# A change to a kernel

A Trainium2 kernel in raw Bass. Each change is traced through the code before it is run; then its result is given, and at the end why.

## The inputs

From the reference program:

~~~python
kernel_name = 'mk_gnn_resnorm_d4_gnn_r32_8fe7c4'
~~~

The reference program's inputs, by name, type and shape:

~~~text
x: float32 [64, 768]
src: int32 [2112]
dst: int32 [2112]
edge_type_3: int32 [2112]
edge_type_8: int32 [2112]
L0_gnn_query_embs: float32 [8, 64, 768]
L0_gnn_W_rel1: float32 [3, 768, 768]
L0_gnn_W_root1: float32 [768, 768]
L0_gnn_b1: float32 [768]
L0_gnn_W_rel2: float32 [3, 768, 768]
L0_gnn_W_root2: float32 [768, 768]
L0_gnn_b2: float32 [768]
L0_gnn_Wg: float32 [768, 1536]
L0_gnn_bg: float32 [768]
L0_gnn_Wq: float32 [768, 1536]
L0_gnn_bq: float32 [768]
L1_gnn_W1: float32 [768, 768]
L1_gnn_b1: float32 [768]
L1_gnn_W2: float32 [768, 768]
L1_gnn_b2: float32 [768]
L2_gnn_W1: float32 [768, 768]
L2_gnn_att_src1: float32 [768]
L2_gnn_att_dst1: float32 [768]
L2_gnn_b1: float32 [768]
L2_gnn_W2: float32 [768, 768]
L2_gnn_att_src2: float32 [768]
L2_gnn_att_dst2: float32 [768]
L2_gnn_b2: float32 [768]
L3_gnn_W1: float32 [8, 768, 768]
L3_gnn_root1: float32 [768, 768]
L3_gnn_b1: float32 [768]
L3_gnn_W2: float32 [8, 768, 768]
L3_gnn_root2: float32 [768, 768]
L3_gnn_b2: float32 [768]
~~~

## The kernel

This version passes the check below. Parts that the changes do not touch are left out, as marked.

~~~python
from contextlib import ExitStack
import concourse.bass as bass
import numpy as np
from concourse import mybir
F32 = mybir.dt.float32
BF16 = mybir.dt.bfloat16
I32 = mybir.dt.int32
ALU = mybir.AluOpType
ACT = mybir.ActivationFunctionType
AX = mybir.AxisListType
P = 128
N = 64
D = 768
HD = D // 2
KC = D // P
E = 2112
EP = 96
ET = E // EP
# ... lines 19 to 21 left out
EPS = 1e-5
SLOPE = 0.2
R3, R8 = 3, 8
MAT = KC * D
FAR = 1e30
NAMES = (["rel1_0", "rel1_1", "rel1_2", "root1", "rel2_0", "rel2_1", "rel2_2", "root2",
          "Wg_h", "Wg_q", "Wq_h", "Wq_q", "gcn1", "gcn2", "gat1", "gat2"]
         + [f"r8a_{r}" for r in range(R8)] + ["r8a_root"] + [f"r8b_{r}" for r in range(R8)] + ["r8b_root"])
LOADS = (["Q", "Wg_q", "rel1_0", "rel1_1", "rel1_2", "root1", "Wg_h", "Wq_h", "Wq_q",
          "rel2_0", "rel2_1", "rel2_2", "root2", "Wg_h", "Wq_h", "Wq_q", "gcn1", "gcn2", "gat1", "gat2",
          ] + [f"r8a_{r}" for r in range(R8)] + ["r8a_root"] + [f"r8b_{r}" for r in range(R8)] + ["r8b_root"])
FIRST_SLOTS = 5
ALL_SLOTS = 8
WIDE_FROM = LOADS.index("gat2")
BIAS = ["L0_b1", "L0_b2", "L0_bq", "L1_b1", "L1_b2", "L2_b1", "L2_b2", "L3_b1", "L3_b2", "L0_bg"]
C_EYE = 0
C_SUM = C_EYE + N
# ... lines 39 to 46 stand in the diff
S_GATHER = S_SEL + Q_TILES * P
G_WIDTH = P + 2 * NB
S_END = S_GATHER + 4 * G_WIDTH
BF16_ONE = 0x3F80
def constants():
    c = np.zeros((P, C_END), np.float32)
    p = np.arange(P)
    same = (p[:, None] % N == p[None, :] % N).astype(np.float32)
    c[:, C_EYE:C_EYE + N] = same[:, :N]
    c[:N, C_SUM + N - 2] = 1
    c[N:, C_SUM + N - 1] = 1
# ... lines 58 to 64 stand in the diff
    one = np.uint16(BF16_ONE)
    p = np.arange(P)
    s[:, S_EYE:S_EYE + P][p[:, None] % N == p[None, :] % N] = one
    for k in range(Q_TILES):
        for i in range(2):
            col = S_SEL + k * P + i * N
            s[np.arange(N), col + np.arange(N)] = one
# ... lines 72 to 85 left out
def ring():
    slots, held, uses, out = [], {}, {}, []
    for i in range(len(LOADS)):
        if i < WIDE_FROM:
            s = i % FIRST_SLOTS
        elif i < WIDE_FROM + ALL_SLOTS - FIRST_SLOTS:
            s = FIRST_SLOTS + i - WIDE_FROM
        else:
            s = slots[i - ALL_SLOTS]
        slots.append(s)
        uses[s] = uses.get(s, 0) + (i >= 2)
        out.append((s, uses[s], held.get(s)))
# ... lines 98 to 104 stand in the diff
        def sb(name, shape, dt=F32):
            return ctx.enter_context(nc.sbuf_tensor(name, shape, dt))
        def sem(name):
            return ctx.enter_context(nc.semaphore(name))
        def sems(what, names):
            return {n: sem(f"{what}_{n}") for n in names}
        ps_t = ctx.enter_context(nc.psum_tensor("ps_t", [P, 2, 512], F32))
        ps_xa = ctx.enter_context(nc.psum_tensor("ps_xa", [P, 2, 512], F32))
        ps_x, ps_acc = ps_xa[:, 0, :], ps_xa[:, 1, :]
        ps_g = ctx.enter_context(nc.psum_tensor("ps_g", [P, 4, 512], F32))
        ps_qi = ps_t[:, :, 0:HD // 2]
        ps_s = ps_t[:, 1, :]
# ... lines 117 to 124 stand in the diff
        q_rows = flat[:, 0:B * D].rearrange("p (b f) -> p b f", b=B)
        qparts = flat[:, B * D:2 * B * D].bitcast(BF16)
        qg_hm = qparts[:, 0:B * D].rearrange("p (b f) -> p b f", b=B)
        lows = qparts[:, B * D:2 * B * D].rearrange("p (b f) -> p b f", b=B)
        work = sb("work", [P, 6144])
        y_s = work[:, 0:4 * HD].rearrange("p (s h f) -> p s h f", s=2, h=2)
        att_s = work[:, 3072:3072 + 2 * D].rearrange("p (t f) -> p t f", t=2)
        prod = work[:, 3072 + 2 * D:3072 + 4 * D].rearrange("p (t f) -> p t f", t=2)
        hot8 = work[:, 0:ET * R8 * N // 2].bitcast(BF16).rearrange("p (t k) -> p t k", t=ET)
        hot3 = flat[:, 0:ET * R3 * N // 2].bitcast(BF16).rearrange("p (t k) -> p t k", t=ET)
        att_rows = sb("att_rows", [P, 4, HD])
        hot_src = att_rows[:, :, :].rearrange("p a b -> p (a b)")[:, 0:ET * P // 2].bitcast(BF16).rearrange("p (t k) -> p t k", t=ET)
        cst = sb("cst", [P, C_END])
        cst16 = sb("cst16", [P, S_END], mybir.dt.uint16)
        bias_sel = sb("bias_sel", [len(BIAS), len(BIAS) * N])
        bias_rows = sb("bias_rows", [len(BIAS), D])
        after3 = ET * R3 * N // 2
        iota = flat[0:EP, after3:after3 + R8 * N]
        iota_i = flat[0:EP, after3 + R8 * N:after3 + 2 * R8 * N].bitcast(I32)
        edges_i = sb("edges_i", [EP, 4, ET], I32)
        edges_f = sb("edges_f", [EP, 4, ET])
        keys = sb("keys", [EP, 2, ET])
        a3 = sb("a3", [P, 3, N])
        a8 = sb("a8", [P, R8 * N])
        cnt8 = work[:, ET * R8 * N // 2:ET * R8 * N // 2 + R8 * N]
        c_sd = sb("c_sd", [P, 2, N])
        c_ds = sb("c_ds", [P, N])
        far = sb("far", [P, N])
        mask = sb("mask", [P, N])
# ... lines 154 to 160 stand in the diff
        parts = flat[:, 2 * B * D:2 * B * D + 2 * HD].bitcast(BF16)
        high = parts[:, 0:2 * HD].rearrange("p (t f) -> p t f", t=2)
        mid, low = parts[:, 2 * HD:3 * HD], parts[:, 3 * HD:4 * HD]
        th = x_low
        qi = sb("qi", [P, HD])
        alpha = xs["b"]
        xt = sb("xt", [P, KC * N])
        qit = sb("qit", [P, KC * N])
        stat = sb("stat", [P, 6])
        mv = sb("mv", [P, 2])
        st = sb("st", [P, 8])
        a_part = sb("a_part", [P, 2])
        diag = sb("diag", [P, N])
        e_t = sb("e_t", [P, 5, N])
# ... lines 175 to 180 stand in the diff
        bits = cst16[:, :].bitcast(BF16)
        eye_b = bits[:, S_EYE:S_EYE + P]
        def sel(k):
            return bits[0:N + 32, S_SEL + k * P:S_SEL + (k + 1) * P]
# ... lines 185 to 187 left out
        def last_of(name):
            return {"hg_g1": 7, "al_g1": 9, "hg_g2": 14, "al_g2": 16, "gcn1": 17, "gcn2": 18, "gat1": 19, "gat2": 20}[name]
        first_load = {"rgcn1": 2, "rgcn2": 9, "r8a": 20, "r8b": 20 + R8 + 1}
# ... lines 191 to 196 left out
        def qi_quarter(h, group, part):
            q = 2 * h + part
            r = h * N + 32 * group
            return qi[r:r + 32, part * HD // 2:(part + 1) * HD // 2], ps_qi[32 * q:32 * q + 32, group, :]
        const_in, edges_in, x_in, bias_in, att_in = (sem(n) for n in ("const_in", "edges_in", "x_in", "bias_in", "att_in"))
        query_in, out_done = sem("query_in"), sem("out_done")
        loaded = [sem(f"loaded_{s}") for s in range(ALL_SLOTS)]
        used = sem("weights_used")
        vec = sem("vec_chain")
        hot3_ready, hot8_ready = sem("hot3_ready"), sem("hot8_ready")
        counts3, counts8 = sem("counts3"), sem("counts8")
        a3_copied, a8_copied = sem("a3_copied"), sem("a8_copied")
        cnt3_ps, cnt8_ps, a3_ready, a8_ready = (sem(n) for n in ("cnt3_ps", "cnt8_ps", "a3_ready", "a8_ready"))
        csd_ready, cds_ps, deg_ready = sem("csd_ready"), sem("cds_ps"), sem("deg_ready")
        q_in, wgq_in = [sem(f"q_in_{k}") for k in range(B // 2)], [sem(f"wgq_in_{h}") for h in range(2)]
# ... lines 212 to 230 stand in the diff
        parts_ready, logits_ps, exp_in, exp_done, alpha_ready, alphat_ps, alphat_ready, mix_done = (
            sems(n, gats) for n in ("parts_ready", "logits_ps", "exp_in", "exp_done", "alpha_ready", "alphat_ps", "alphat_ready", "mix_done"))
        result = sem("result")
        block = ctx.enter_context(nc.Block())
        @block.sync
        def _(sp):
            sp.dma_start(edges_i[:, :, :], edges).then_inc(edges_in, 16)
            def load(i):
                s, _, before = RING[i]
                if before is not None:
                    sp.wait_ge(used, before + 1)
                sp.dma_start(slot(i), weights[NAMES.index(LOADS[i])]).then_inc(loaded[s], 16)
            wq, wq_from = (a.rearrange("p (c n) -> p c n", c=KC) for a in (slot(1), weights[NAMES.index("Wg_q")]))
            for k in range(B // 2):
# ... lines 245 to 249 left out
                if k == 0:
                    sp.dma_start(cst[:, :], consts).then_inc(const_in, 16)
# ... lines 252 to 254 left out
            for h in range(2):
                sp.dma_start(xs["in"][h * N:(h + 1) * N, :], x[:, h * HD:(h + 1) * HD]).then_inc(x_in, 16)
# ... lines 257 to 263 left out
            for k in range(4):
                for h in range(2):
                    sp.dma_start(att_rows[h * N:(h + 1) * N, k, :],
                                 att[k:k + 1, h * HD:(h + 1) * HD].to_broadcast([N, HD])).then_inc(att_in, 16)
            for i in range(FIRST_SLOTS, len(LOADS)):
                if i == WIDE_FROM:
                    sp.wait_ge(tile_red["g2"], TILES)
                load(i)
            sp.wait_ge(result, 1)
            for h in range(2):
                sp.dma_start(out[:, h * HD:(h + 1) * HD], xs["y"][h * N:(h + 1) * N, :]).then_inc(out_done, 16)
            sp.wait_ge(out_done, 32)
        @block.gpsimd
        def _(pool):
            nc.gpsimd.iota(iota_i, [[1, R8 * N]], base=0, channel_multiplier=0).then_inc(iota_made, 1)
            nc.gpsimd.memset(power[:, :], -0.5).then_inc(power_set, 1)
            pool.wait_ge(power_set, 1)
# ... lines 281 to 286 stand in the diff
            nc.gpsimd.tensor_tensor(dinv_row[:, :], dinv_row[:, :], power[:, :], ALU.pow).then_inc(dinv_ready, 1)
            pool.wait_ge(dinv_ready, 2)
            for n in range(4):
                pool.wait_ge(var_ready, n + 1)
                nc.gpsimd.tensor_tensor(st[:, 4:5], st[:, 3:4], power[:, 0:1], ALU.pow).then_inc(rstd_ready, 1)
        @block.tensor
        def _(pe):
            mm = nc.tensor.matmul
            def weights_of(i):
                pe.wait_ge(loaded[RING[i][0]], 16 * RING[i][1])
                return slot(i).rearrange("p (c n) -> p c n", c=KC)
            def bias(name, to):
                i = BIAS.index(name)
                for h in range(2):
                    mm(to[h * N:(h + 1) * N, :], bias_pick(i), bias_rows[:, h * HD:(h + 1) * HD],
                       start=True, stop=False)
# ... lines 303 to 322 stand in the diff
                m = h * (B // 2) + k
                if h == 0:
                    pe.wait_ge(q_in[k], 16)
                if k == 0:
# ... lines 327 to 329 left out
                dst = ps_g[:, m % 4, 0:HD]
                for c in range(KC):
                    ins = mm(dst, qt[:, k, c, :], wq[:, c, h * HD:(h + 1) * HD], start=c == 0, stop=c == KC - 1)
                if m == B - 1:
                    ins.then_inc(used, 2)
                else:
                    ins.then_inc(qg_ps, 1)
# ... lines 337 to 339 left out
            for t in range(ET):
                ins = mm(ps_t[:, 0, 0:R3 * N], hot_src[0:EP, t, :], hot3[0:EP, t, :], start=t == 0, stop=t == ET - 1)
            ins.then_inc(counts3, 1)
# ... lines 343 to 346 left out
            mm(ps_t[:, 1, 0:R3 * N], one[0:N, :], raw3[0:N, :], start=True, stop=True).then_inc(cnt3_ps, 1)
            pe.wait_ge(csd_ready, 1)
            mm(ps_x[:, 0:N], c_sd[0:N, :, :].rearrange("p a n -> p (a n)"), eye[0:N, :], start=True, stop=True)
            mm(ps_x[:, N:2 * N], one[0:N, :], c_sd[0:N, 0, :], start=True, stop=True).then_inc(cds_ps, 1)
# ... lines 351 to 353 left out
            for t in range(ET):
                ins = mm(ps_t[:, 0, :], hot_src[0:EP, t, :], hot8[0:EP, t, :], start=t == 0, stop=t == ET - 1)
            ins.then_inc(counts8, 1)
            query_block(1, 3)
            pe.wait_ge(a8_copied, 1)
# ... lines 359 to 376 stand in the diff
                    if p >= 2:
                        pe.wait_ge(y_v[name], p - 1)
# ... lines 379 to 389 stand in the diff
                        pe.wait_ge(y_a[name], p + 1)
                    for h in range(2):
                        rhs = y_s[:, p % 2, h, :] if p < pairs else y_s[:, p % 2, 0, :]
                        ins = mm(to[h * N:(h + 1) * N, :], adj(p) if p < pairs else odd(h), rhs,
                                 start=False, stop=p == steps - 1)
# ... lines 395 to 417 stand in the diff
                for i in range(2):
                    for h in range(2):
                        for part, src in enumerate((high[:, 0, :], mid, low)):
                            if i == 0 and h == 0:
                                pe.wait_ge(*((hg_high[g], 1), (hg_split[g], 1), (hg_split[g], 2))[part])
                            ins = mm((ps_t[:, h, 0:HD] if i == 0 else ps_g[:, 2 + h, 0:HD]), gather(i, h, part), src,
                                     start=part == 0, stop=part == 2)
                    ins.then_inc(gathered[g], 1)
# ... lines 426 to 428 left out
                def add(t):
# ... lines 430 to 438 left out
                    for h in range(2):
                        dst = ps_g[:, 2 * (t % 2) + h, 0:HD]
                        mm(dst, eye_b, qg_hm[:, b, h * HD:(h + 1) * HD], start=True, stop=False)
                        ins = mm(dst, sel(t % Q_TILES), lows[0:N + 32, b, h * HD:(h + 1) * HD], start=False, stop=True)
                    ins.then_inc(tile_sum[g], 1)
                def reduce(t):
# ... lines 445 to 450 left out
                    for q in range(4):
                        ins = mm(ps_qi[32 * q:32 * q + 32, t // half, :], cst[:, w0:w0 + 32],
                                 prod[:, t % 2, q * HD // 2:(q + 1) * HD // 2],
                                 start=t % half == 0, stop=t % half == half - 1)
                    ins.then_inc(tile_red[g], 1)
                for t in range(TILES + 2):
                    if t < TILES:
                        add(t)
                    if t >= 2:
                        reduce(t - 2)
                    if t == TILES:
# ... lines 462 to 472 stand in the diff
                pe.wait_ge(parts_ready[name], 3)
                mm(ps_s[:, 0:N], one, diag[:, :], start=True, stop=True)
                mm(ps_s[:, N:N + 1], cst[:, C_PAIR:C_PAIR + P], a_part[:, 1:2], start=True, stop=True).then_inc(logits_ps[name], 1)
                keep_clock(KEEP_EXP)
                pe.wait_ge(alpha_ready[name], 1)
                mm(ps_x[:, 0:N], e_t[0:N, 3:5, :].rearrange("p a n -> p (a n)"), eye[0:N, :],
                   start=True, stop=True).then_inc(alphat_ps[name], 1)
                pe.wait_ge(alphat_ready[name], 2)
                for h in range(2):
                    ins = mm(acc[h * N:(h + 1) * N, :], al_t[:, h, :], qi[:, :], start=False, stop=True)
                ins.then_inc(mix_done[name], 1)
                if name == "gat1":
                    keep_clock(KEEP_RELU)
# ... lines 486 to 489 left out
            def pair8(p):
                return a8[:, 2 * p * N:(2 * p + 1) * N]
            load = 2
# ... lines 493 to 495 left out
            conv("rgcn1", load, xs["in"], pair3, odd3, R3, acc2)
            gate("g1", load + 4)
            load += 7
            bias("L0_b2", acc2)
            keep_clock(KEEP_ALPHA)
            conv("rgcn2", load, xs["b"], pair3, odd3, R3, acc2)
            gate("g2", load + 4)
# ... lines 503 to 538 stand in the diff
                if m < B - 1:
                    act.wait_ge(qg_ps, m + 1)
                else:
                    act.wait_ge(used, 2)
                if m >= 2:
                    act.wait_ge(qg_split, m - 1)
                copy(high[:, m % 2, :], ps_g[:, m % 4, 0:HD]).then_inc(qg_high, 1)
                h, k = m // (B // 2), m % (B // 2)
                cols = slice(h * HD, (h + 1) * HD)
                act.wait_ge(qg_high, m + 1)
                for hh in range(2):
                    r = slice(hh * N, (hh + 1) * N)
                    copy(qg_hm[r, 2 * k + hh, cols], high[r, m % 2, :]).then_inc(qg_placed, 1)
                act.wait_ge(qg_mid, m + 1)
# ... lines 553 to 574 stand in the diff
                    act.wait_ge(gathered[g], b // 4 + 1)
                    copy(*gathered_rows(b)).then_inc(rows_a[g], 1)
                for t in range(TILES):
                    if t == TILES // 2 + 3:
# ... lines 579 to 581 left out
                        act.wait_ge(tile_prod[g], t - 1)
                    nc.scalar.activation(att_s[:, t % 2, :].rearrange("p (h f) -> p h f", h=2),
                                         ps_g[:, 2 * (t % 2):2 * (t % 2) + 2, 0:HD], ACT.Sigmoid).then_inc(tile_sig[g], 1)
                gate_sums(1)
# ... lines 586 to 593 stand in the diff
            y_copy("rgcn1", R3)
            gate("g1")
            t_copy("rgcn2")
            y_copy("rgcn2", R3)
            gate("g2")
            t_copy("gcn1")
            t_copy("gcn2")
            for name in gats:
                t_copy(name)
                act.wait_ge(exp_in[name], 1)
                nc.scalar.activation(e_t[:, 1, :], e_t[:, 0, :], ACT.Exp, bias=st[:, 7:8]).then_inc(exp_done[name], 1)
            t_copy("r8a")
            y_copy("r8a", R8)
            t_copy("r8b")
            y_copy("r8b", R8)
        @block.vector
        def _(dve):
            v = nc.vector
            made = [0]
            def link(ins):
                made[0] += 1
                ins.then_inc(vec, 1)
                dve.wait_ge(vec, made[0])
# ... lines 617 to 623 stand in the diff
            dve.wait_ge(iota_made, 1)
            link(v.tensor_copy(iota, iota_i))
            link(v.scalar_tensor_tensor(out=keys[:, 0, :], in0=f_t3, scalar=float(N), in1=f_dst, op0=ALU.mult, op1=ALU.add))
            link(v.scalar_tensor_tensor(out=keys[:, 1, :], in0=f_t8, scalar=float(N), in1=f_dst, op0=ALU.mult, op1=ALU.add))
# ... lines 628 to 634 left out
            def split_block(m):
                h, k = m // (B // 2), m % (B // 2)
                cols = slice(h * HD, (h + 1) * HD)
# ... lines 638 to 644 left out
                for hh in range(2):
                    ins = v.tensor_copy(lows[0:N, 2 * k + hh, cols], low[hh * N:(hh + 1) * N, :])
                tell(ins, qg_split, m + 1)
            def one_hot8(half):
                t = slice(half * ET // 2, (half + 1) * ET // 2)
                v.tensor_tensor(hot8[0:EP, t, :], keys[:, 1, t].unsqueeze(2).to_broadcast([EP, ET // 2, R8 * N]),
                                iota.unsqueeze(1).to_broadcast([EP, ET // 2, R8 * N]), ALU.is_equal).then_inc(hot8_ready, 1)
# ... lines 652 to 664 left out
            for rows, r, to in ((0, 0, 0), (1, 1, 0), (0, 2, 1), (1, 2, 2)):
                half, cols = slice(rows * N, (rows + 1) * N), slice(r * N, (r + 1) * N)
                v.tensor_tensor(a3[half, to, :], raw3[half, cols], cnt3[half, cols], ALU.mult).then_inc(a3_ready, 1)
            dve.wait_ge(cds_ps, 1)
            link(v.tensor_copy(c_ds[:, :], ps_x[:, 0:N]))
            link(v.tensor_reduce(deg[:, :], c_ds[:, :], AX.X, ALU.add))
            v.tensor_copy(dinv_row[:, :], ps_x[:, N:2 * N]).then_inc(deg_ready, 1)
            one_hot8(1)
            for m in range(2, B):
                if m == B - 1:
                    dve.wait_ge(counts8, 1)
                    tell(v.tensor_copy(a8[:, :], ps_t[:, 0, :]), a8_copied)
                split_block(m)
            def rest_of_adjacency():
                dve.wait_ge(cnt8_ps, 1)
                link(v.tensor_scalar(cnt8[:, :], ps_acc[:, :], 1.0, None, ALU.max))
                link(v.reciprocal(cnt8[:, :], cnt8[:, :]))
                by_pair = [m[half * N:(half + 1) * N, :].rearrange("p (q r n) -> p q r n", q=R8 // 2, r=2)
                           for half in range(2) for m in (a8, cnt8)]
                for half in range(2):
# ... lines 685 to 697 stand in the diff
                        dve.wait_ge(y_done[name], p + 1)
                    else:
# ... lines 700 to 718 stand in the diff
                tell(v.tensor_copy(mid[:, :], x_low[:, :]), hg_split[g], 1)
                v.tensor_tensor(low[:, :], x_low[:, :], mid[:, :], ALU.subtract).then_inc(hg_split[g], 1)
                for b in range(0, B, 2):
                    dve.wait_ge(gathered[g], b // 4 + 1)
# ... lines 723 to 728 left out
                for t in range(TILES):
                    b = t // Q_TILES
                    if t == TILES // 2 + 3:
                        gate_sums(0)
                    dve.wait_ge(tile_sig[g], t + 1)
                    if t >= 2:
# ... lines 735 to 759 stand in the diff
            relu("rgcn1", h_ready["g1"], acc2)
            gate("g1")
            v.tensor_tensor(xs["b"][:, :], alpha[:, :], xs["a"][:, :], ALU.add).then_inc(state["rgcn2"], 1)
            t_copy("rgcn2")
# ... lines 764 to 784 stand in the diff
                v.tensor_scalar(diag[:, :], eye, a_part[:, 0:1], None, ALU.mult).then_inc(parts_ready[name], 1)
                dve.wait_ge(logits_ps[name], 1)
                link(v.tensor_copy(st[:, 5:6], ps_s[:, N:N + 1]))
                link(v.tensor_scalar(e_t[:, 0, :], ps_s[:, 0:N], st[:, 5:6], None, ALU.add))
                link(v.scalar_tensor_tensor(out=e_t[:, 2, :], in0=e_t[:, 0, :], scalar=SLOPE, in1=e_t[:, 0, :],
                                            op0=ALU.mult, op1=ALU.max))
                link(v.tensor_tensor(e_t[:, 2, :], e_t[:, 2, :], mask[:, :], ALU.mult))
                link(v.tensor_tensor(e_t[:, 0, :], e_t[:, 2, :], far[:, :], ALU.add))
                link(v.tensor_reduce(st[:, 6:7], e_t[:, 0, :], AX.X, ALU.max))
                v.tensor_scalar(st[:, 7:8], st[:, 6:7], -1.0, None, ALU.mult).then_inc(exp_in[name], 1)
                dve.wait_ge(exp_done[name], 1)
                link(v.tensor_tensor_reduce(e_t[:, 2, :], e_t[:, 1, :], c_ds[:, :], 1.0, 0.0, ALU.mult, ALU.add, st[:, 5:6]))
                link(v.reciprocal(st[:, 6:7], st[:, 5:6]))
                v.tensor_scalar(e_t[:, 3:5, :], e_t[:, 2, :].unsqueeze(1).to_broadcast([P, 2, N]), st[:, 6:7], None, ALU.mult).then_inc(alpha_ready[name], 1)
                dve.wait_ge(alphat_ps[name], 1)
                for h in range(2):
                    r = slice(h * N, (h + 1) * N)
                    v.tensor_copy(al_t[r, h, :], ps_x[r, 0:N]).then_inc(alphat_ready[name], 1)
# ... lines 803 to 820 stand in the diff
    get = {k: np.asarray(v) for k, v in inputs.items()}
    def chunked(w):
        return w.reshape(KC, P, -1).transpose(1, 0, 2).reshape(P, -1)
    mats = {"root1": get["L0_gnn_W_root1"], "root2": get["L0_gnn_W_root2"],
            "Wg_h": get["L0_gnn_Wg"][:, :D].T, "Wg_q": get["L0_gnn_Wg"][:, D:].T,
            "Wq_h": get["L0_gnn_Wq"][:, :D].T, "Wq_q": get["L0_gnn_Wq"][:, D:].T,
            "gcn1": get["L1_gnn_W1"], "gcn2": get["L1_gnn_W2"], "gat1": get["L2_gnn_W1"], "gat2": get["L2_gnn_W2"],
# ... lines 828 to 830 left out
    for r in range(R8):
# ... lines 832 to 855 left out
~~~

## The check

Each version is built for the chip and then run in the instruction-level simulator with its race detector on. The run must end, and the outputs must be finite and agree with the reference within bounds. A version can fail by a data race, a semaphore race, a deadlock, NaN or inf, wrong values, a read of memory that it has not written, or a refusal by the build. The simulator fills memory that was never written with NaN and refuses most reads of bytes that still belong to an earlier tile. The race detector takes semaphore waits and drains, with what follows from them, as order. Queue order serves between TensorE's matmuls and transposes, except in the row-tile case below; on another engine it does not order a compute instruction's write after an earlier compute instruction's read, whatever the distance. It also counts as data races, when nothing orders them, two engines on one PSUM bank and 32-partition quadrant, reads included; two matmuls from different row tiles of one tiling mode into one bank and quadrant; and two Pool instructions in which different Q7 cores both read or both write the same 16 partitions, the cores being counted from each operand's start partition. A wait on an engine's compute instruction covers its earlier compute instructions. Most reads of SBUF or PSUM bytes last written under another tensor's name are refused, padding included.

## Change 1, to the kernel above

~~~diff
--- before.py
+++ after.py
@@ -39,8 +39,10 @@
 C_AVG = C_SUM + 2 * N - 2
 C_DIF = C_AVG + P
 C_PAIR = C_DIF + P
-C_ONE = C_PAIR + P
-C_END = C_ONE + P
+C_MEAN = C_PAIR + P
+C_ONE = C_MEAN + P
+C_ID = C_ONE + P
+C_END = C_ID + P
 Q_TILES = TILES // B
 S_EYE = 0
 S_SEL = S_EYE + P
@@ -58,7 +60,9 @@
     c[:, C_AVG:C_AVG + P] = same / 2
     c[:, C_DIF:C_DIF + P] = np.eye(P, dtype=np.float32) - same / 2
     c[:, C_PAIR:C_PAIR + P] = same
+    c[:, C_MEAN:C_MEAN + P] = same / D
     c[:, C_ONE:C_ONE + P] = 1
+    c[:, C_ID:C_ID + P] = np.eye(P, dtype=np.float32)
     return c
 def bf16_constants():
     s = np.zeros((P, S_END), np.uint16)
@@ -98,7 +102,11 @@
         held[s] = i
     return out
 RING = ring()
-KEEP_ALPHA, KEEP_NORM, KEEP_NORM_BIAS, KEEP_PARTS, KEEP_EXP, KEEP_RELU = 6, 8, 3, 6, 12, 4
+KEEP_ALPHA, KEEP_NORM, KEEP_NORM_BIAS, KEEP_PARTS, KEEP_EXP, KEEP_RELU = 6, 4, 1, 6, 12, 4
+CHUNKS = [h * KC // 2 + k for k in range(KC // 2) for h in range(2)]
+VAR_AT = 3
+LATE = 4
+TURNS = ["rgcn1", "g1_h", "g1_q", "rgcn2", "g2_h", "g2_q", "gcn1", "gcn2", "gat1", "gat2", "r8a", "r8a_x", "r8b"]
 CONVS = ["rgcn1", "rgcn2", "gcn1", "gcn2", "gat1", "gat2", "r8a", "r8b"]
 def build(nc, x, edges, consts, consts16, picks, biases, query_t, query, att, weights, out):
     with ExitStack() as ctx:
@@ -117,8 +125,9 @@
         acc, acc2 = ps_acc[:, 0:HD], ps_t[:, 0, 0:HD]
         acc_alpha = ps_x[:, 0:HD]
         keep = ps_g[:, 3, 0:HD]
-        qit_ps = [ps_acc[:, 0:3 * N], ps_t[:, 1, 0:3 * N]]
-        xt_ps = [ps_x[:, 0:3 * N], ps_t[:, 1, 0:3 * N]]
+        late_ps = ps_t[:, 1, 0:2 * N]
+        def early_ps(turn):
+            return (ps_acc if turn.endswith("_q") else ps_x)[:, 0:LATE * N]
         w_ring = sb("w_ring", [P, FIRST_SLOTS, MAT])
         gatebuf = sb("gatebuf", [P, ALL_SLOTS - FIRST_SLOTS, MAT])
         flat = gatebuf[:, :, :].rearrange("p a b -> p (a b)")
@@ -154,7 +163,6 @@
         dinv_row = sb("dinv_row", [P, N])
         dinv_col = sb("dinv_col", [P, 1])
         deg = sb("deg", [P, 1])
-        ahat = sb("ahat", [P, N])
         xs = {n: sb(f"x_{n}", [P, HD]) for n in ("in", "a", "b", "y")}
         cnt3, raw3 = xs["b"][:, 0:R3 * N], xs["b"][:, R3 * N:2 * R3 * N]
         x_low = sb("x_low", [P, HD])
@@ -175,6 +183,7 @@
         al_t = sb("al_t", [P, 2, N])
         power = sb("power", [P, N])
         table = sb("table", [P, 1])
+        identity = cst[:, C_ID:C_ID + P]
         eye, one = cst[:, C_EYE:C_EYE + N], cst[:, C_ONE:C_ONE + P]
         def bias_pick(i):
             return bias_sel[:, i * N:(i + 1) * N]
@@ -212,19 +221,20 @@
         qg_ps, qg_high, qg_read, qg_split = sem("qg_ps"), sem("qg_high"), sem("qg_read"), sem("qg_split")
         qg_mid, qg_placed = sem("qg_mid"), sem("qg_placed")
         const16_in = sem("const16_in")
-        state = sems("state", CONVS)
-        xt_done = sems("xt_done", CONVS)
-        xt_copied = sems("xt_copied", CONVS)
+        state = sems("state", CONVS[1:])
+        xt_done, xt_early, xt_late = sem("xt_done"), sem("xt_early"), sem("xt_late")
         relational = ["rgcn1", "rgcn2", "r8a", "r8b"]
         y_done, y_v, y_a, y_used, summed = (sems(n, relational) for n in ("y_done", "y_v", "y_a", "y_used", "summed"))
         gates = ["g1", "g2"]
-        h_ready, ht_done, ht_copied, hg_high, hg_split = (sems(n, gates) for n in ("h_ready", "ht_done", "ht_copied", "hg_high", "hg_split"))
+        h_ready, hg_high, hg_split = (sems(n, gates) for n in ("h_ready", "hg_high", "hg_split"))
         gathered, rows_v, rows_a = (sems(n, gates) for n in ("gathered", "rows_v", "rows_a"))
         qi_v, qi_a = sems("qi_v", gates), sems("qi_a", gates)
         tile_sum, tile_sig, tile_prod, tile_red = (sems(n, gates) for n in ("tile_sum", "tile_sig", "tile_prod", "tile_red"))
-        tanh_done, qit_done, qit_copied, al_done = (
-            sems(n, gates) for n in ("tanh_done", "qit_done", "qit_copied", "al_done"))
-        mv_ready, mv_ps, var_ready, rstd_ready = (sem(n) for n in ("mv_ready", "mv_ps", "var_ready", "rstd_ready"))
+        tanh_done, al_done = (sems(n, gates) for n in ("tanh_done", "al_done"))
+        sum_ready, mean_ps, square_ready, square_ps, var_ready, rstd_ready = (
+            sem(n) for n in ("sum_ready", "mean_ps", "square_ready", "square_ps", "var_ready", "rstd_ready"))
+        mv_ready, mv_ps, x_ready = (sem(n) for n in ("mv_ready", "mv_ps", "x_ready"))
+        zeros_set, gcn_copied, gcn_summed = sem("zeros_set"), sem("gcn_copied"), sem("gcn_summed")
         dinv_ready, power_set, iota_made = sem("dinv_ready"), sem("power_set"), sem("iota_made")
         a3_zeros = sem("a3_zeros")
         gats = ["gat1", "gat2"]
@@ -281,6 +291,8 @@
             for half in range(2):
                 nc.gpsimd.memset(a3[half * N:(half + 1) * N, 2 - half, :], 0.0).then_inc(a3_zeros, 1)
                 pool.wait_ge(a3_zeros, half + 1)
+            nc.gpsimd.memset(al_t[:, :, :], 0.0).then_inc(zeros_set, 1)
+            pool.wait_ge(zeros_set, 1)
             pool.wait_ge(deg_ready, 1)
             nc.gpsimd.tensor_tensor(dinv_col[:, :], deg[:, :], power[:, 0:1], ALU.pow).then_inc(dinv_ready, 1)
             pool.wait_ge(dinv_ready, 1)
@@ -303,20 +315,22 @@
             def keep_clock(n):
                 for _ in range(n):
                     mm(keep, eye_b, bits[:, 0:HD], start=True, stop=True)
-            def step_w(i, lhs, start, stop, to, chunks=range(KC)):
+            def step_w(i, lhs, start, stop, to, chunks=range(KC), turn=None):
                 w = weights_of(i)
-                for c in chunks:
+                for k in chunks:
+                    if turn and k in (0, LATE):
+                        pe.wait_ge(xt_late if k else xt_early, TURNS.index(turn) + 1)
                     for h in range(2):
-                        ins = mm(to[h * N:(h + 1) * N, :], lhs(c), w[:, c, h * HD:(h + 1) * HD],
-                                 start=start and c == 0, stop=stop and c == KC - 1)
-                if c == KC - 1:
+                        ins = mm(to[h * N:(h + 1) * N, :], lhs[:, k * N:(k + 1) * N], w[:, CHUNKS[k], h * HD:(h + 1) * HD],
+                                 start=start and k == 0, stop=stop and k == KC - 1)
+                if k == KC - 1:
                     ins.then_inc(used, 1)
-            def transposed(src, rhs, done, to=xt_ps):
-                for c in range(KC):
-                    h, k = c % 2, c // 2
-                    ins = mm(to[h][:, k * N:(k + 1) * N], src[h * N:(h + 1) * N, k * P:(k + 1) * P],
-                             rhs[h * N:(h + 1) * N, :], start=True, stop=True)
-                ins.then_inc(done, 1)
+            def transposed(src, rhs, turn):
+                for k in range(KC // 2):
+                    dst = early_ps(turn)[:, k * P:(k + 1) * P] if 2 * k < LATE else late_ps
+                    ins = mm(dst, src[:, k * P:(k + 1) * P], rhs, start=True, stop=True)
+                    if 2 * k + 2 >= LATE:
+                        ins.then_inc(xt_done, 1)
             wq = slot(1).rearrange("p (c n) -> p c n", c=KC)
             qt = slot(0)[:, 0:KC * B * L].rearrange("p (k c r) -> p k c r", k=B // 2, c=KC)
             def query_block(h, k):
@@ -359,18 +373,26 @@
             mm(ps_acc[:, :], one[0:N, :], a8[0:N, :], start=True, stop=True).then_inc(cnt8_ps, 1)
             pe.wait_ge(bias_in, 32)
             bias("L0_b1", acc2)
-            def gcn(name, load, src, to):
-                pe.wait_ge(state[name], 1)
-                transposed(src, ahat, xt_done[name])
-                pe.wait_ge(xt_copied[name], 2)
-                step_w(load, lambda c: xt[:, c * N:(c + 1) * N], False, True, to)
+            def gcn1(load):
+                pe.wait_ge(state["gcn1"], 1)
+                transposed(xs["y"], identity, "gcn1")
+                step_w(load, xt, True, False, acc, range(VAR_AT), "gcn1")
+                variance(0)
+                step_w(load, xt, False, True, acc, range(VAR_AT, KC), "gcn1")
+                pe.wait_ge(gcn_copied, 1)
+                for h in range(2):
+                    ins = mm(acc2[h * N:(h + 1) * N, :], al_t[:, h, :], y_s[:, 0, 0, :], start=False, stop=True)
+                ins.then_inc(gcn_summed, 1)
+            def gcn2(load):
+                pe.wait_ge(state["gcn2"], 1)
+                transposed(xs["a"], al_t[:, :, :].rearrange("p h n -> p (h n)"), "gcn2")
+                step_w(load, xt, False, True, acc, turn="gcn2")
             def conv(name, load, src, adj, odd, rels, to):
                 if name == "rgcn1":
                     pe.wait_ge(x_in, 32)
                 else:
                     pe.wait_ge(state[name], 1)
-                transposed(src, eye, xt_done[name])
-                pe.wait_ge(xt_copied[name], 2)
+                transposed(src, identity, name)
                 pairs = rels // 2
                 steps = pairs + rels % 2
                 def times_w(p):
@@ -379,11 +401,15 @@
                         pe.wait_ge(y_a[name], p - 1)
                     ws = [weights_of(load + 2 * p + r) for r in range(2)]
                     for h in range(2):
-                        for c in range(KC):
+                        for k in range(KC):
+                            if p == 0 and h == 0 and k in (0, LATE):
+                                pe.wait_ge(xt_late if k else xt_early, TURNS.index(name) + 1)
                             for r in range(2):
-                                ins = mm(ps_g[r * N:(r + 1) * N, 2 * (p % 2) + h, 0:HD], xt[:, c * N:(c + 1) * N],
-                                         ws[r][:, c, h * HD:(h + 1) * HD], start=c == 0, stop=c == KC - 1)
+                                ins = mm(ps_g[r * N:(r + 1) * N, 2 * (p % 2) + h, 0:HD], xt[:, k * N:(k + 1) * N],
+                                         ws[r][:, CHUNKS[k], h * HD:(h + 1) * HD], start=k == 0, stop=k == KC - 1)
                         ins.then_inc(*((used, 2) if h else (y_done[name], 1)))
+                        if name == "r8a" and p == 0 and h == 0:
+                            variance(2)
                 def times_a(p):
                     pe.wait_ge(y_v[name], p + 1)
                     if p < pairs:
@@ -395,23 +421,28 @@
                     ins.then_inc(summed[name] if p == steps - 1 else y_used[name], 1)
                 for p in range(pairs):
                     times_w(p)
+                    if name == "r8a" and p == 1:
+                        pe.wait_ge(x_ready, 3)
+                        transposed(xs["in"], identity, "r8a_x")
                     if p:
                         times_a(p - 1)
                 if rels % 2:
-                    step_w(load + 2 * pairs, lambda c: xt[:, c * N:(c + 1) * N], True, True, ps_g[:, 2 * (pairs % 2), 0:HD])
+                    step_w(load + 2 * pairs, xt, True, True, ps_g[:, 2 * (pairs % 2), 0:HD])
                     times_a(pairs - 1)
-                step_w(load + rels, lambda c: xt[:, c * N:(c + 1) * N], False, False, to)
+                if name == "r8a":
+                    step_w(load + rels, qit, False, False, to, turn="r8a_x")
+                else:
+                    step_w(load + rels, xt, False, False, to)
                 times_a(steps - 1)
             def gate(g, load):
                 if g == "g1":
                     pe.wait_ge(a8_ready, 2)
                 bias("L0_bg", acc)
                 pe.wait_ge(h_ready[g], 1)
-                transposed(xs["a"], eye, ht_done[g])
-                pe.wait_ge(ht_copied[g], 2)
-                step_w(load, lambda c: xt[:, c * N:(c + 1) * N], False, True, acc)
+                transposed(xs["a"], identity, f"{g}_h")
+                step_w(load, xt, False, True, acc, turn=f"{g}_h")
                 def alpha_of_h(chunks):
-                    step_w(load + 1, lambda c: xt[:, c * N:(c + 1) * N], False, False, acc_alpha, chunks)
+                    step_w(load + 1, xt, False, False, acc_alpha, chunks)
                 bias("L0_bq", acc_alpha)
                 alpha_of_h(range(0, 2))
                 pe.wait_ge(const16_in, 16)
@@ -462,11 +493,16 @@
                         alpha_of_h(range(4, KC))
                 pe.wait_ge(qi_v[g], 4)
                 pe.wait_ge(qi_a[g], 4)
-                transposed(qi, eye, qit_done[g], qit_ps)
-                pe.wait_ge(qit_copied[g], 2)
-                step_w(load + 2, lambda c: qit[:, c * N:(c + 1) * N], False, True, acc_alpha)
-            def norm(n):
-                pe.wait_ge(mv_ready, n + 1)
+                transposed(qi, identity, f"{g}_q")
+                step_w(load + 2, qit, False, True, acc_alpha, turn=f"{g}_q")
+            def mean(n):
+                pe.wait_ge(sum_ready, n + 1)
+                mm(ps_s[:, 0:1], cst[:, C_MEAN:C_MEAN + P], st[:, 0:1], start=True, stop=True).then_inc(mean_ps, 1)
+            def variance(n):
+                pe.wait_ge(square_ready, n + 1)
+                mm(ps_s[:, 1:2], cst[:, C_MEAN:C_MEAN + P], st[:, 1:2], start=True, stop=True).then_inc(square_ps, 1)
+            def last_norm():
+                pe.wait_ge(mv_ready, 1)
                 mm(ps_s[:, 0:2], cst[:, C_AVG:C_AVG + P], mv[:, :], start=True, stop=True)
                 mm(ps_s[:, 2:3], cst[:, C_DIF:C_DIF + P], mv[:, 0:1], start=True, stop=True).then_inc(mv_ps, 1)
             def attend(name):
@@ -503,36 +539,40 @@
             load += 7
             bias("L1_b1", acc2)
             keep_clock(KEEP_ALPHA + KEEP_NORM)
-            norm(0)
+            mean(0)
             keep_clock(KEEP_NORM)
-            gcn("gcn1", load, xs["in"], acc2)
+            gcn1(load)
             bias("L1_b2", acc)
-            gcn("gcn2", load + 1, xs["a"], acc)
+            gcn2(load + 1)
             keep_clock(KEEP_NORM)
-            norm(1)
+            mean(1)
             keep_clock(KEEP_NORM)
             for k, name in enumerate(gats):
-                src = xs["in"] if k == 0 else xs["a"]
+                src = xs["y"] if k == 0 else xs["a"]
                 pe.wait_ge(state[name], 1)
-                transposed(src, eye, xt_done[name])
-                pe.wait_ge(xt_copied[name], 2)
-                step_w(load + 2 + k, lambda c: xt[:, c * N:(c + 1) * N], True, True, acc2)
+                transposed(src, identity, name)
+                step_w(load + 2 + k, xt, True, False, acc2, range(VAR_AT), name)
+                if k == 0:
+                    variance(1)
+                step_w(load + 2 + k, xt, False, True, acc2, range(VAR_AT, KC), name)
                 bias(f"L2_b{k + 1}", acc)
                 keep_clock(KEEP_PARTS)
                 attend(name)
             bias("L3_b1", acc2)
             keep_clock(KEEP_NORM_BIAS)
-            norm(2)
+            mean(2)
             keep_clock(KEEP_NORM)
             load += 4
-            conv("r8a", load, xs["in"], pair8, None, R8, acc2)
+            conv("r8a", load, xs["y"], pair8, None, R8, acc2)
             bias("L3_b2", acc)
             conv("r8b", load + 1 + R8, xs["a"], pair8, None, R8, acc)
-            norm(3)
+            last_norm()
         @block.scalar
         def _(act):
             copy = nc.scalar.copy
-            half_t = slice(3 * N, 6 * N)
+            def t_copy(turn, to=xt):
+                act.wait_ge(xt_done, 2 * TURNS.index(turn) + 2)
+                copy(to[:, LATE * N:], late_ps).then_inc(xt_late, 1)
             act.wait_ge(power_set, 1)
             nc.scalar.activation(table[:, :], power[:, 0:1], ACT.Sigmoid)
             for m in range(B):
@@ -553,22 +593,25 @@
                 for hh in range(2):
                     r, other = slice(hh * N, (hh + 1) * N), slice((1 - hh) * N, (2 - hh) * N)
                     copy(qg_hm[other, 2 * k + hh, cols], mid[r, :]).then_inc(qg_placed, 1)
-            def t_copy(name):
-                act.wait_ge(xt_done[name], 1)
-                copy(xt[:, half_t], xt_ps[1]).then_inc(xt_copied[name], 1)
             def y_copy(name, rels):
                 for p in range(rels // 2):
                     act.wait_ge(used, first_load[name] + 2 * p + 2)
                     if p >= 2:
                         act.wait_ge(y_used[name], p - 1)
-                    copy(y_s[:, p % 2, 1, :], ps_g[:, 2 * (p % 2) + 1, 0:HD]).then_inc(y_a[name], 1)
+                    dst, src = y_s[:, p % 2, 1, :], ps_g[:, 2 * (p % 2) + 1, 0:HD]
+                    if name == "r8a":
+                        act.wait_ge(rstd_ready, 3)
+                        nc.scalar.activation(dst, src, ACT.Copy, scale=st[:, 4:5]).then_inc(y_a[name], 1)
+                    else:
+                        copy(dst, src).then_inc(y_a[name], 1)
+                    if name == "r8a" and p == 1:
+                        t_copy("r8a_x", qit)
             def gate(g):
                 def gate_sums(group):
                     act.wait_ge(tile_red[g], (group + 1) * TILES // 2)
                     for part in range(2):
                         copy(*qi_quarter(1, group, part)).then_inc(qi_a[g], 1)
-                act.wait_ge(ht_done[g], 1)
-                copy(xt[:, half_t], xt_ps[1]).then_inc(ht_copied[g], 1)
+                t_copy(f"{g}_h")
                 act.wait_ge(used, last_of(f"hg_{g}"))
                 copy(high[:, 0, :], acc).then_inc(hg_high[g], 1)
                 for b in range(1, B, 2):
@@ -586,8 +629,7 @@
                 act.wait_ge(qi_v[g], 4)
                 act.wait_ge(qi_a[g], 4)
                 nc.scalar.activation(th[:, :], qi[:, :], ACT.Tanh).then_inc(tanh_done[g], 1)
-                act.wait_ge(qit_done[g], 1)
-                copy(qit[:, half_t], qit_ps[1]).then_inc(qit_copied[g], 1)
+                t_copy(f"{g}_q", qit)
                 act.wait_ge(used, last_of(f"al_{g}"))
                 nc.scalar.activation(alpha[:, :], acc_alpha, ACT.Sigmoid).then_inc(al_done[g], 1)
             t_copy("rgcn1")
@@ -617,7 +659,6 @@
             def tell(ins, s, value=1):
                 ins.then_inc(s, 1)
                 dve.wait_ge(s, value)
-            half_t = slice(0, 3 * N)
             f_src, f_dst, f_t3, f_t8 = (edges_f[:, k, :] for k in range(4))
             dve.wait_ge(edges_in, 16)
             link(v.tensor_copy(edges_f[:, :, :], edges_i[:, :, :]))
@@ -685,13 +726,16 @@
                     m, scale = by_pair[2 * half:2 * half + 2]
                     v.tensor_tensor(m[:, :, 0, :], m[:, :, half, :], scale[:, :, half, :], ALU.mult).then_inc(a8_ready, 1)
                 dve.wait_ge(dinv_ready, 2)
-                link(v.scalar_tensor_tensor(out=ahat[:, :], in0=c_sd[:, 0, :], scalar=dinv_col[:, :], in1=dinv_row[:, :],
-                                            op0=ALU.mult, op1=ALU.mult))
+                dve.wait_ge(zeros_set, 1)
+                for h in range(2):
+                    r = slice(h * N, (h + 1) * N)
+                    link(v.scalar_tensor_tensor(out=al_t[r, h, :], in0=c_sd[r, 0, :], scalar=dinv_col[r, :], in1=dinv_row[r, :],
+                                                op0=ALU.mult, op1=ALU.mult))
                 link(v.tensor_scalar(mask[:, :], c_ds[:, :], 0.0, None, ALU.is_gt))
                 link(v.tensor_scalar(far[:, :], mask[:, :], 1.0, FAR, ALU.subtract, ALU.mult))
-            def t_copy(name):
-                dve.wait_ge(xt_done[name], 1)
-                v.tensor_copy(xt[:, half_t], xt_ps[0]).then_inc(xt_copied[name], 1)
+            def t_copy(turn, to=xt):
+                dve.wait_ge(xt_done, 2 * TURNS.index(turn) + 1)
+                v.tensor_copy(to[:, 0:LATE * N], early_ps(turn)).then_inc(xt_early, 1)
             def y_copy(name, rels):
                 for p in range((rels + 1) // 2):
                     if p < rels // 2:
@@ -700,19 +744,26 @@
                         dve.wait_ge(used, first_load[name] + rels)
                     if p >= 2:
                         dve.wait_ge(y_used[name], p - 1)
-                    v.tensor_copy(y_s[:, p % 2, 0, :], ps_g[:, 2 * (p % 2), 0:HD]).then_inc(y_v[name], 1)
+                    dst, src = y_s[:, p % 2, 0, :], ps_g[:, 2 * (p % 2), 0:HD]
+                    if name == "r8a":
+                        v.tensor_scalar(dst, src, st[:, 4:5], None, ALU.mult).then_inc(y_v[name], 1)
+                    else:
+                        v.tensor_copy(dst, src).then_inc(y_v[name], 1)
+                    if name == "r8a" and p == 1:
+                        t_copy("r8a_x", qit)
             def relu(name, done, src):
                 if name in gats:
                     dve.wait_ge(mix_done[name], 1)
                 elif name in relational:
                     dve.wait_ge(summed[name], 1)
+                elif name == "gcn1":
+                    dve.wait_ge(gcn_summed, 1)
                 else:
                     dve.wait_ge(used, last_of(name))
                 v.tensor_scalar(xs["a"][:, :], src, 0.0, None, ALU.max).then_inc(done, 1)
             def gate(g):
                 h = xs["a"]
-                dve.wait_ge(ht_done[g], 1)
-                v.tensor_copy(xt[:, half_t], xt_ps[0]).then_inc(ht_copied[g], 1)
+                t_copy(f"{g}_h")
                 dve.wait_ge(used, last_of(f"hg_{g}"))
                 dve.wait_ge(hg_high[g], 1)
                 link(v.tensor_tensor(x_low[:, :], acc, high[:, 0, :], ALU.subtract))
@@ -735,25 +786,37 @@
                         dve.wait_ge(tile_red[g], t - 1)
                     v.tensor_tensor(prod[:, t % 2, :], att_s[:, t % 2, :], q_rows[:, b, :], ALU.mult).then_inc(tile_prod[g], 1)
                 gate_sums(1)
-                dve.wait_ge(qit_done[g], 1)
-                v.tensor_copy(qit[:, half_t], qit_ps[0]).then_inc(qit_copied[g], 1)
+                t_copy(f"{g}_q", qit)
                 dve.wait_ge(tanh_done[g], 1)
                 link(v.tensor_tensor(th[:, :], th[:, :], h[:, :], ALU.subtract))
                 if g == "g2":
                     link(v.tensor_tensor(xs["a"][:, :], xs["a"][:, :], xs["in"][:, :], ALU.add))
                 dve.wait_ge(al_done[g], 1)
                 link(v.tensor_tensor(alpha[:, :], alpha[:, :], th[:, :], ALU.mult))
-            def norm(n, done, dst):
+            def center(n, other, res, done):
+                y = xs["y"]
+                tell(v.tensor_tensor_reduce(y[:, :], other, res, 1.0, 0.0, ALU.add, ALU.add, st[:, 0:1]), sum_ready, n + 1)
+                dve.wait_ge(mean_ps, n + 1)
+                link(v.tensor_copy(st[:, 2:3], ps_s[:, 0:1]))
+                tell(v.tensor_scalar(y[:, :], y[:, :], st[:, 2:3], None, ALU.subtract), done, 1)
+            def scale(n):
+                y = xs["y"]
+                v.tensor_tensor_reduce(x_low[:, :], y[:, :], y[:, :], 1.0, 0.0, ALU.mult, ALU.add, st[:, 1:2]).then_inc(square_ready, 1)
+                dve.wait_ge(square_ps, n + 1)
+                v.tensor_scalar(st[:, 3:4], ps_s[:, 1:2], EPS, None, ALU.add).then_inc(var_ready, 1)
+                dve.wait_ge(rstd_ready, n + 1)
+                tell(v.tensor_scalar(xs["in"][:, :], y[:, :], st[:, 4:5], None, ALU.mult), x_ready, n + 1)
+            def last_norm():
                 y = xs["y"]
                 link(v.bn_stats(stat[:, :], y[:, :]))
                 v.bn_aggr(mv[:, :], stat[:, :]).then_inc(mv_ready, 1)
-                dve.wait_ge(mv_ps, n + 1)
+                dve.wait_ge(mv_ps, 1)
                 link(v.tensor_copy(st[:, 0:3], ps_s[:, 0:3]))
                 link(v.tensor_scalar(st[:, 5:6], ps_s[:, 1:2], EPS, None, ALU.add))
                 v.scalar_tensor_tensor(out=st[:, 3:4], in0=st[:, 2:3], scalar=st[:, 2:3], in1=st[:, 5:6],
                                        op0=ALU.mult, op1=ALU.add).then_inc(var_ready, 1)
-                dve.wait_ge(rstd_ready, n + 1)
-                v.tensor_scalar(dst[:, :], y[:, :], st[:, 0:1], st[:, 4:5], ALU.subtract, ALU.mult).then_inc(done, 1)
+                dve.wait_ge(rstd_ready, 4)
+                v.tensor_scalar(y[:, :], y[:, :], st[:, 0:1], st[:, 4:5], ALU.subtract, ALU.mult).then_inc(result, 1)
             t_copy("rgcn1")
             rest_of_adjacency()
             y_copy("rgcn1", R3)
@@ -764,21 +827,25 @@
             y_copy("rgcn2", R3)
             relu("rgcn2", h_ready["g2"], acc2)
             gate("g2")
-            link(v.tensor_tensor(xs["y"][:, :], alpha[:, :], xs["a"][:, :], ALU.add))
-            norm(0, state["gcn1"], xs["in"])
+            center(0, alpha[:, :], xs["a"][:, :], state["gcn1"])
             t_copy("gcn1")
+            scale(0)
+            dve.wait_ge(used, last_of("gcn1"))
+            v.tensor_scalar(y_s[:, 0, 0, :], acc, st[:, 4:5], None, ALU.mult).then_inc(gcn_copied, 1)
             relu("gcn1", state["gcn2"], acc2)
             t_copy("gcn2")
             dve.wait_ge(used, last_of("gcn2"))
-            dve.wait_ge(state["gcn1"], 1)
-            link(v.tensor_tensor(xs["y"][:, :], acc, xs["in"][:, :], ALU.add))
-            norm(1, state["gat1"], xs["in"])
+            center(1, acc, xs["in"][:, :], state["gat1"])
             dve.wait_ge(att_in, 16 * 8)
-            link(v.memset(al_t[:, :, :], 0.0))
             for k, name in enumerate(gats):
                 t_copy(name)
+                if k == 0:
+                    scale(1)
                 dve.wait_ge(used, last_of(name))
-                link(v.tensor_copy(qi[:, :], acc2))
+                if k == 0:
+                    link(v.tensor_scalar(qi[:, :], acc2, st[:, 4:5], None, ALU.mult))
+                else:
+                    link(v.tensor_copy(qi[:, :], acc2))
                 for a in range(2):
                     tell(v.tensor_tensor_reduce(x_low[:, :], qi[:, :], att_rows[:, 2 * k + a, :], 1.0, 0.0,
                                                 ALU.mult, ALU.add, a_part[:, a:a + 1]), parts_ready[name], a + 1)
@@ -803,18 +870,16 @@
                 if k == 0:
                     relu(name, state["gat2"], acc)
             dve.wait_ge(mix_done["gat2"], 1)
-            dve.wait_ge(state["gat1"], 1)
-            link(v.tensor_tensor(xs["y"][:, :], acc, xs["in"][:, :], ALU.add))
-            norm(2, state["r8a"], xs["in"])
+            center(2, acc, xs["in"][:, :], state["r8a"])
             t_copy("r8a")
+            scale(2)
             y_copy("r8a", R8)
             relu("r8a", state["r8b"], acc2)
             t_copy("r8b")
             y_copy("r8b", R8)
             dve.wait_ge(summed["r8b"], 1)
-            dve.wait_ge(state["r8a"], 1)
             link(v.tensor_tensor(xs["y"][:, :], acc, xs["in"][:, :], ALU.add))
-            norm(3, result, xs["y"])
+            last_norm()
 def kernel(**inputs):
     import concourse.bacc as bacc
     from concourse.bass_utils import run_bass_kernel_spmd
~~~

### Trace

1. Hunks in order.
 - Constants: new `C_MEAN` (`same / D`) and `C_ID` (128x128 identity) columns in `cst`.
 - Constants of control: `CHUNKS`, `VAR_AT = 3`, `LATE = 4`, `TURNS`; smaller keep counts.
 - PSUM: `late_ps = ps_t[:, 1, 0:2 * N]`, `early_ps` in `ps_x` or `ps_acc`, in place of `xt_ps` and `qit_ps`.
 - SBUF: `ahat` goes; `al_t` holds the normalised adjacency; `identity` is a view.
 - Semaphores: shared `xt_done`, `xt_early`, `xt_late`; new sum, mean, square, x_ready, zeros and gcn ones.
 - Pool: `memset` of `al_t`.
 - PE: `step_w` by turn, two-chunk `transposed`, `gcn1`, `gcn2`, `mean`, `variance`, `last_norm`, extra transpose in `r8a`.
 - ACT: one `t_copy` for the late part, scaled `y_copy`.
 - DVE: `t_copy` for the early part, `center`, `scale`, `last_norm`, scaled copies.

2. Chunk order. `CHUNKS` is [0, 3, 1, 4, 2, 5]. `transposed` multiplies `src[:, k*P:(k+1)*P]` transposed by `identity`; columns 0..63 give chunk k of half 0 and 64..127 chunk k of half 1, so slots 2k and 2k+1 hold weight chunks k and 3+k. This agrees. All 128 rows contract, so the transposes use a single row tile.

3. Shared counts. In `transposed`, `2 * k + 2 >= LATE` holds for k = 1 and k = 2, so each turn adds 2 to `xt_done`. For "gcn1" (index 6) DVE waits 13 and ACT waits 14; PE then waits `xt_early` or `xt_late` at 7. Each semaphore has one incrementing engine, and the three engines visit the turns in `TURNS` order: rgcn1, g1_h, g1_q, rgcn2, g2_h, g2_q, gcn1, and so on to r8a, r8a_x, r8b. No wait can be met by a foreign increment.

4. Is `xt` overwritten while PE still reads it? The copies wait for a transpose issued after the old readers, and a wait on PE covers its earlier instructions. Closed by `act.wait_ge(xt_done, 2 * TURNS.index(turn) + 2)` and its DVE partner.

5. `al_t`. Pool clears it and increments `zeros_set`; DVE waits before writing `al_t[r, h, :]`, the diagonal blocks. In `gcn1`, output half h contracts all 128 rows, with the other half zero, giving `ahat.T` times the row-scaled product. In `gcn2` the flattened `al_t` does the same inside the transpose. The attention code rewrites the same blocks only after `alphat_ps`. The math and order close.

6. Mean. `st[:, 0:1]` sums 384 values per partition, and `C_MEAN` adds the two halves over 768. `center` copies `ps_s[:, 0:1]` through `link` before incrementing `state`, so the following transpose cannot meet that read. Closed.

7. Variance in `gcn1`. The printed line `ps_s = ps_t[:, 1, :]` is unchanged, and `late_ps` is `ps_t[:, 1, 0:128]`. Both are bank 1 of `ps_t`. `variance(0)` writes `ps_s[:, 1:2]`, which is column 1 of `late_ps` on all 128 partitions. Does anything place it after ACT's `copy(to[:, LATE * N:], late_ps)`?
 PE for turn 6: `transposed` writes `late_ps` at k = 2 and brings `xt_done` to 14. `step_w(..., range(VAR_AT), "gcn1")` runs k = 0, 1, 2. The test `k in (0, LATE)` fires only at k = 0, waiting `xt_early` >= 7, a DVE count. Then `variance(0)` waits `square_ready` >= 1.

8. Could `square_ready` carry ACT's copy? DVE runs `center(0, ...)`, then `t_copy("gcn1")`, waiting `xt_done` >= 13, then the reduce in `scale(0)` that increments `square_ready`. No wait on ACT lies between; its last one is `al_done["g2"]`, which precedes this turn. ACT meanwhile waits 14 and copies with `xt_late` as its only signal. PE waits `xt_late` >= 7 only at k = 4, in the second `step_w`, after `variance(0)`. So the variance matmul and ACT's read of column 1 have no order.

9. This is a race on the same bytes, and on one bank and all four quadrants. The Trainium skill's PSUM page says a TensorE write and a ScalarE access to the same bank and quadrant collide, and that guarding goes by bank and quadrant. If the write lands first, one column of the transposed state is replaced too. DVE's read of `ps_s[:, 1:2]` in `scale` also touches the bank without waiting for ACT.

10. The other uses. `variance(1)` in gat1 follows `range(VAR_AT)` again, with the same gap: the `xt_late` wait comes in the second `step_w`. `variance(2)` in r8a runs after the full `for k in range(KC)` at p = 0, h = 0, which includes the k = 4 wait, so it closes.

11. Earlier turns. For g_q the early part is in `ps_acc`, whose readers finished before `hg_split`; its late part follows `qi_v` and `qi_a`. For g_h, `bias("L0_bq", acc_alpha)` reuses `ps_x` after `xt_early`, and `gathered` reuses `ps_t` after `xt_late`. Nothing fails before gcn1.

12. Remaining places. `bias("L1_b2", acc)` follows `gcn_copied`, after DVE's read of `acc`. In r8a the transpose of `xs["in"]` waits `x_ready` >= 3 and fills `qit`; ACT and DVE both reach it at p = 1, so no cycle appears. `center(1, ...)` has one PSUM input. The ACT copy scaled by `st[:, 4:5]` is a per-partition scale, which the Trainium skill's ScalarE page allows. `st[:, 3:4]` and `st[:, 4:5]` are handed over by `var_ready` and `rstd_ready`. No deadlock is found.

13. Forecast: the first certain fault is the unordered pair of step 8, PE's variance write against ACT's late copy in bank 1 of `ps_t`, at gcn1. It holds on every schedule because no semaphore chain joins them; gat1 repeats it. Wrong values are only a possible consequence. A data race is expected.

Verdict before the run: it fails with a data race (chance of passing: 4 in 100).

### Result

The version failed with a data race.

~~~text
PsumBankConflict: PSUM bank conflict (core 0): PE WRITE(ps_t) and the earlier Activation READ(ps_t) both use PSUM bank 1, partitions 0-31, and nothing orders them: the earlier instruction is Activation instruction #136 and engine PE is only synchronized with Activation instructions through #135.
Prior Instruction I-2051 : ACT TensorCopy wait:S[xt_done]>=14 out=[dt.float32@xt_set+256:[[384, 128], [1, 128]]] in=[dt.float32@ps_t_set+512:[[1024, 128], [1, 128]]]  update:S[xt_late]++1
Current Instruction I-1277 :  PE Matmult wait:S[square_ready]>=1 out=[dt.float32@ps_t_set+513:[[1024, 128], [1, 1]]] in=[dt.float32@st_set+1:[[8, 128], [1, 1]], dt.float32@cst_set+574:[[958, 128], [1, 128]]] start_tensor_calc=True stop_tensor_calc=True tile_size=(128, 128) tile_position=(0, 0)  update:S[square_ps]++1
~~~

## Trying a fix

Steps 7 and 8 found it: Activation #136 is the late copy at `xt_done` 14, and the PE write at +513 is `variance(0)`. Moving `VAR_AT` past slot 4 puts the existing `xt_late` wait first, and mends `variance(1)` of step 10 too.

~~~diff
--- before.py
+++ after.py
@@ -105,5 +105,5 @@
 KEEP_ALPHA, KEEP_NORM, KEEP_NORM_BIAS, KEEP_PARTS, KEEP_EXP, KEEP_RELU = 6, 4, 1, 6, 12, 4
 CHUNKS = [h * KC // 2 + k for k in range(KC // 2) for h in range(2)]
-VAR_AT = 3
+VAR_AT = 5
 LATE = 4
 TURNS = ["rgcn1", "g1_h", "g1_q", "rgcn2", "g2_h", "g2_q", "gcn1", "gcn2", "gat1", "gat2", "r8a", "r8a_x", "r8b"]
~~~

With `range(5)` the first `step_w` reaches slot 4 and waits on `xt_late`, so both variance matmuls and the later DVE reads follow ACT's copy. Slot 5 remains for the second call, so `used` still rises once per load. ACT's copy needs only `xt_done`, and DVE's `scale` waits on nothing that PE holds back in a cycle. The remaining risk is a later fault that the first one hid, perhaps around `r8a_x` or the scaled copies. Chance of passing: 88 in 100.

The patched version passed the check.

The run confirms the order that the patch supplies: the message is gone, though the patched version was not run on a chip. The patch cures the fault, as the `xt_late` wait at slot 4 now precedes `variance(0)` and `variance(1)`. `variance(0)` and `variance(1)` each now stand behind five chunks and ahead of one, where three stood on either side; `VAR_AT` does not place `variance(2)`.

## Why change 1 failed

The rule is in the message and on the Trainium skill's PSUM page: the accesses of two engines to one bank and quadrant need an order between them, which semaphore waits can give directly or through a third engine. Before the change PE waited `xt_copied` for 2, one count each from DVE and ACT, straight after the transposes, and `norm` ran outside that stretch. If the two accesses overlap, the page gives PSUM_COLLISION and wrong data, so a run on a chip could end with that error and wrong results; it was not run there.

The trace in hindsight. Steps 7 and 8 decided it, and the message bears them out.

Step 10's second gap, in gat1, follows from the code but is not named by the message. It closes in the patched version with the same line. The passing run agrees with the trace on the shared counts and on `al_t`.

To carry over. When a PSUM access is moved ahead of a wait, such as a small matmul between a transpose and the wait for its evacuation, check whether another engine may still be using that bank and quadrant, at whatever address, and whether the waits in front of it cover that engine's access, directly or through a chain.
